# A change to a kernel

A Trainium2 kernel in raw Bass. Each change is traced through the code before it is run; then its result is given, and at the end why.

## The inputs

From the reference program:

~~~python
kernel_name = 'mk_seq_postln_d1_jaxref_r8_6c5482'
~~~

The reference program's inputs, by name, type and shape:

~~~text
L0_attn_x: float32 [32, 256, 128]
L0_attn_W_attn: float32 [384, 128]
L0_attn_W_proj: float32 [128, 128]
L0_attn_lora_attn_A: float32 [128, 64]
L0_attn_lora_attn_B: float32 [64, 384]
L0_attn_lora_proj_A: float32 [128, 64]
L0_attn_lora_proj_B: float32 [64, 128]
L0_attn_bn_gamma: float32 [384]
L0_attn_bn_beta: float32 [384]
L0_ffn_router_ln_scale: float32 [128]
L0_ffn_router_ln_bias: float32 [128]
L0_ffn_router_w: float32 [8, 128]
L0_ffn_router_b: float32 [8]
L0_ffn_expert_ln_scale: float32 [8, 128]
L0_ffn_expert_ln_bias: float32 [8, 128]
L0_ffn_w1: float32 [8, 512, 128]
L0_ffn_b1: float32 [8, 512]
L0_ffn_w2: float32 [8, 128, 512]
L0_ffn_b2: float32 [8, 128]
~~~

## The kernel

This version passes the check below. Parts that the changes do not touch are left out, as marked.

~~~python
from contextlib import ExitStack
import concourse.bass as bass
from concourse import mybir
F32 = mybir.dt.float32
BF16 = mybir.dt.bfloat16
F16 = mybir.dt.float16
I32 = mybir.dt.int32
U32 = mybir.dt.uint32
ALU = mybir.AluOpType
ACT = mybir.ActivationFunctionType
AXX = mybir.AxisListType.X
P = 128
MASKED = -1e30
EPS_BN = 1e-5
EPS_POST = 1e-5
EPS_FFN = 1e-6
RSQRT_GUESS = float(0x5F3759DF)
RSQRT_OPS = 14
class Progress:
    def __init__(self, eng, sem):
        self.eng, self.sem, self.base, self.n = eng, sem, 0, 0
    def did(self, ins):
        ins.then_inc(self.sem, 1)
        self.n += 1
    def settle(self):
        self.eng.wait_ge(self.sem, self.base + self.n)
def wait(eng, sem, value):
    if isinstance(value, int) and value <= 0:
        return
    eng.wait_ge(sem, value)
def run_steps(eng, step, total, unroll, front, back, progress=None, per_step=0):
    loops = (total - front - back) // unroll
    for k in range(front):
        step(k, k % unroll, k // unroll, k)
    if loops:
        start = progress.n if progress else 0
        with eng.Fori(0, loops) as i:
            if progress:
                progress.base = eng.snap(i * (unroll * per_step))
            for j in range(front, front + unroll):
                step(eng.snap(i * unroll + j), j % unroll, eng.snap(i + j // unroll), None)
            if progress:
                assert progress.n - start == unroll * per_step, (progress.n - start, unroll * per_step)
        if progress:
            progress.base, progress.n = 0, start + loops * unroll * per_step
    for k in range(front + loops * unroll, total):
        step(k, k % unroll, k // unroll, k)
def build(nc, x, w_attn, w_proj, la_a, la_b, lp_a, lp_b, gamma, beta, r_ls, r_lb, r_w, r_b,
          e_ls, e_lb, w1, b1, w2, b2, out):
    NB, T, C = x.shape
    E, H, _ = w1.shape
    R = la_a.shape[1]
    HC = H // P
    NTOK = NB * T
    NT = NTOK // P
    TPB = T // P
    CAP = NTOK + P
    DUMMY = E * CAP
    NTILE = 2 * NT + E - 1 + 1
    NTILE += NTILE % 2
    assert C == P and TPB == 2
    queue = nc.dram_tensor("queue", [DUMMY + E * P, P], F32, kind="Internal").ap()
    yrows = nc.dram_tensor("yrows", [NTILE * P, P], F32, kind="Internal").ap()
    with ExitStack() as ctx:
        def sb(name, shape, dt=F32):
            return ctx.enter_context(nc.sbuf_tensor(name, shape, dt))
        def sem(name):
            return ctx.enter_context(nc.semaphore(name))
        bank = [ctx.enter_context(nc.psum_tensor(f"bank{i}", [P, 512], F32)) for i in range(8)]
# ... lines 70 to 74 left out
        oh_all = sb("oh_all", [P, NT, 2, E])
        pos_all = sb("pos_all", [P, NT, 2], I32)
# ... lines 77 to 79 left out
        def late(shape):
            n, at = 1, late_used[0]
            for d in shape[1:]:
                n *= d
            late_used[0] += n
            assert late_used[0] <= NTOK
            names = "abcd"[:len(shape) - 1]
            return xT[:, at:at + n].rearrange(f"p ({' '.join(names)}) -> p {' '.join(names)}",
                                              **dict(zip(names, shape[1:])))
        ident = sb("ident", [P, P])
        ident_b = sb("ident_b", [P, P], BF16)
        mask_b = sb("mask_b", [P, P], BF16)
        before = sb("before", [P, P], F16)
# ... lines 93 to 98 left out
        iota_e = sb("iota_e", [P, E])
        part = sb("part", [P, 1])
        one_col = sb("one_col", [P, 1])
        s_const, s_par, s_go = sem("s_const"), sem("s_par"), sem("s_go")
        s_pe, s_dve, s_act, s_pool = sem("s_pe"), sem("s_dve"), sem("s_act"), sem("s_pool")
        CH, RING = 4, 4
        NCH = NT // CH
# ... lines 106 to 131 left out
        MT = sb("MT", [P, P])
# ... lines 133 to 139 left out
        RW = sb("RW", [P, E])
# ... lines 141 to 149 left out
        U = 4
        xTs = sb("xTs", [P, 2, T])
        zT = sb("zT", [P, 2, T])
        vs = sb("vs", [P, U, TPB, P])
        nmax, rsum = sb("nmax", [P, 2, TPB]), sb("rsum", [P, U, TPB])
        rinv = sb("rinv", [P, 2, TPB])
        pr = sb("pr", [P, 2, 3, P])
        prT = sb("prT", [P, 2, 3, P])
        st6, mv = sb("st6", [P, TPB, 6]), sb("mv", [P, 2, TPB, 2])
        vv = sb("vv", [P, 2, 2, TPB])
        lnv = sb("lnv", [P, 2, 2, TPB])
        rr_all = sb("rr_all", [P, NB, 2, TPB])
        xh = sb("xh", [P, U, TPB, P])
        xhT = sb("xhT", [P, 2, TPB, P])
        mx8 = sb("mx8", [P, TPB, 8])
        ix8 = sb("ix8", [P, TPB, 8], U32)
        m_sum = sb("m_sum", [P, 2, TPB, E], F16)
        base_h = sb("base_h", [P, TPB, E], F16)
        ohc = sb("ohc", [P, TPB, 2, E])
        ohr = sb("ohr", [P, TPB, 2, E])
        pos_i = sb("pos_i", [P, U, TPB, 2], I32)
        (s_xts, s_z, s_v, s_zs, s_vs, s_sc, s_mx, s_p, s_pt, s_pts, s_y, s_xh, s_xht, s_xhts,
         s_lg, s_oh, s_rk, s_pos, s_vv, s_ln, s_rr, s_yr) = [sem(n) for n in (
            "s_xts", "s_z", "s_v", "s_zs", "s_vs", "s_sc", "s_mx", "s_p", "s_pt", "s_pts", "s_y", "s_xh",
            "s_xht", "s_xhts", "s_lg", "s_oh", "s_rk", "s_pos", "s_vv", "s_ln", "s_rr", "s_yr")]
        s_scat = [sem(f"s_scat{i}") for i in range(U)]
        cnt = sb("cnt", [P, E])
        tiles, incl, tb0 = sb("tiles", [P, E]), sb("incl", [P, E]), sb("tb0", [P, E])
        ebase = sb("ebase", [P, E])
        shift = sb("shift", [P, E + 1])
        e_iota = sb("e_iota", [1, E + 1])
# ... lines 181 to 192 left out
        gd = sb("gd", [P, NT])
        s_tot, s_tab, s_pad, s_padd, s_zero, s_gd, s_ge, s_gates = [sem(n) for n in (
            "s_tot", "s_tab", "s_pad", "s_padd", "s_zero", "s_gd", "s_ge", "s_gates")]
        XR = 4
# ... lines 197 to 214 left out
        N_PARAM = 14
        s_own_dve, s_own_pool = sem("s_own_dve"), sem("s_own_pool")
        def own_wait(eng, s_own):
            eng.sem_inc(s_own, 1)
        out_v = out.rearrange("b (j p) c -> b p j c", p=P)
        block = ctx.enter_context(nc.Block())
        @block.sync
        def _(sp):
            def load_chunk(c, slot):
                sp.dma_start(xin[:, slot, :, 0:P], x_chunks[c]).then_inc(s_xin[slot], 16)
            for c in range(RING):
                load_chunk(c, c)
            with nc.allow_non_contiguous_dma(reason="small parameters, transposed"):
                for dst, src in ((wa[:], w_attn.rearrange("(i a) c -> i a c", a=3)), (wp[:], w_proj),
# ... lines 229 to 234 left out
                    sp.dma_start(dst, src).then_inc(s_par, 16)
            sp.dma_start(b2_bc[:], b2.partition_broadcast(P)).then_inc(s_go, 16)
            with sp.Fori(1, NCH // RING) as i:
                for j in range(RING):
# ... lines 239 to 242 left out
            sp.dma_start(queue[DUMMY:DUMMY + E * P, :].rearrange("(a p) c -> p a c", p=P),
                         zeros[:, :].unsqueeze(1).to_broadcast([P, E, P])).then_inc(s_zero, 16)
            def load_expert(e, slot):
                wait(sp, s_w2t, e - 1)
                wait(sp, s_w1f, e - 1)
                sp.dma_start(w1n[:, slot], w1[e].rearrange("(k p) d -> p k d", p=P)).then_inc(s_w[slot], 16)
                sp.dma_start(w2n[:, slot], w2[e]).then_inc(s_w[slot], 16)
                sp.dma_start(b1r[:, slot], b1[e].unsqueeze(0)).then_inc(s_w[slot], 16)
            for e in range(2):
                load_expert(e, e)
# ... lines 253 to 255 left out
            for q in range(U):
                sp.wait_ge(s_scat[q], 16 * 2 * TPB * (NB // U))
            sp.wait_ge(s_padd, 16 * E)
            sp.wait_ge(s_zero, 16)
            sp.wait_ge(s_tab, 1)
            def load_rows(j, slot):
                wait(sp, s_gt, j - XR + 1)
                row = sp.value_load(tab_row[0:1, bass.ds(j, 1)], min_val=0, max_val=DUMMY + (E - 1) * P)
                sp.dma_start(xg[:, slot], queue[bass.ds(row, P), :]).then_inc(s_xg[slot], 16)
            def ffn_step(k, slot, use, known):
                if known is None or known < NTILE:
                    load_rows(k, slot)
                if known is None or known >= 4:
                    j = k - 4
                    wait(sp, s_ys, j + 1)
                    sp.dma_start(yrows[bass.ds(j * P, P), :], ysb[:, slot]).then_inc(s_yo[slot], 16)
            run_steps(sp, ffn_step, NTILE + 4, XR, 4, 4)
            def store_step(b, slot, use, known):
                wait(sp, s_os, b + 1)
                sp.dma_start(out_v[b], osb[:, slot]).then_inc(s_out[slot], 16)
# ... lines 276 to 279 left out
        def _(pool):
# ... lines 281 to 317 left out
            def scatter_step(b, q, use, known):
                wait(pool, s_pos, b + 1)
                own_wait(pool, s_own_pool)
                for t in range(TPB):
                    for c in range(2):
                        pool.indirect_dma_start(
                            out=queue, out_offset=bass.IndirectOffsetOnAxis(pos_i[:, q, t, c:c + 1], 0),
                            in_=xh[:, q, t, :], in_offset=None).then_inc(s_scat[q], 16)
            run_steps(pool, scatter_step, NB, U, 0, 0)
            pool.wait_ge(s_pad, 1)
# ... lines 328 to 330 left out
            for q in range(XR):
                n = len(range(q, NTILE, XR))
                pool.wait_ge(s_yo[q], 16 * n)
            def gather_step(b, q, use, known):
                s = q % 2
                wait(pool, s_comb, b - 1)
                pool.tensor_copy(yidx[:, s], ypos[:, bass.ds(b * TPB, TPB), :]).then_inc(s_yi, 1)
                wait(pool, s_yi, b + 1)
                own_wait(pool, s_own_pool)
                for t in range(TPB):
                    for c in range(2):
                        pool.indirect_dma_start(
                            out=gy[:, s, t, c, :], out_offset=None, in_=yrows,
                            in_offset=bass.IndirectOffsetOnAxis(yidx[:, s, t, c:c + 1], 0)).then_inc(s_gy[s], 16)
# ... lines 345 to 347 left out
        def _(pe):
# ... lines 349 to 351 left out
            def gram_zero(start):
                return mm(gram, zeros[:], xin[:, 0, 0, 0:P + 1], start=start, stop=not start)
            pe.wait_ge(s_xin[0], 16)
            gram_zero(True)
            def chunk_step(k, q, use, known):
                pe.wait_ge(s_xin[q], use * 16 + 16)
                wait(pe, s_ev[q % 2], use * 2 + q // 2)
                for t in range(CH):
                    tr(bank[q % 2][:, t * P:(t + 1) * P], xin[:, q, t, 0:P], ident[:])
                for t in range(CH):
                    last = mm(gram, xin[:, q, t, 0:P], xin[:, q, t, 0:P + 1], start=False, stop=False)
                last.then_inc(s_t1, 1)
            run_steps(pe, chunk_step, NCH, RING, RING, 0)
            gram_zero(False)
            def round_opens(r):
                wait(pe, s_fold_dve, r)
# ... lines 368 to 370 left out
            tr(bank[0][0:R, 0:P], aA[:], ident[:])
            tr(bank[0][0:R, P:2 * P], pA[:], ident[:]).then_inc(s_fold_pe, 1)
            round_opens(1)
            mm(bank[1][:, 0:3 * P], aAT[:], aB[:], start=True, stop=True)
            mm(bank[2][:, 0:P], wp[:], ident[:], start=True, stop=False)
            mm(bank[2][:, 0:P], pB[:], pAT[:], start=False, stop=True)
            mm(bank[3][0:1, 0:P], cov[:, P:P + 1], ident[:], start=True, stop=True).then_inc(s_fold_pe, 1)
            round_opens(2)
            for a in range(3):
# ... lines 380 to 385 left out
            for g in range(3):
                last = mm(bank[1][:, g * (P + 1):(g + 1) * (P + 1)], wmT[:, g * P:(g + 1) * P], cov[:],
                          start=True, stop=True)
            last.then_inc(s_fold_pe, 1)
            round_opens(4)
            mm(bank[2][:, 0:P], wn[:, 0, :], wn[:, 1, :], start=True, stop=True)
# ... lines 392 to 394 left out
            mm(bank[3][:, 2 * P:2 * P + E], rl_bc[:], rwT[:], start=True, stop=False)
            mm(bank[3][:, 2 * P:2 * P + E], inv_c[:], rb[:], start=False, stop=True).then_inc(s_fold_pe, 1)
            round_opens(5)
            def expert_step(e, q, use, known):
                pe.wait_ge(s_w[q], use * 48 + 48)
                wait(pe, s_w1c, e - 1)
                wait(pe, s_w2c, e - 1)
                for h in range(HC):
                    last = tr(bank[q][:, h * P:(h + 1) * P], w1n[:, q, h, :], ident[:])
                last.then_inc(s_w1t, 1)
                for h in range(HC):
                    last = tr(bank[2 + q][:, h * P:(h + 1) * P], w2n[:, q, h * P:(h + 1) * P], ident[:])
                last.then_inc(s_w2t, 1)
                pe.wait_ge(s_w1c, e + 1)
                pe.wait_ge(s_lbc, e + 1)
                wait(pe, s_w1o, e - 1)
                mm(bank[4 + q][:], l_bc[:, q, :], w1raw[:, q, :], start=True, stop=False)
                mm(bank[4 + q][:], inv_c[:], b1r[:, q, :], start=False, stop=True).then_inc(s_w1f, 1)
            run_steps(pe, expert_step, E, 2, 2, 0)
            pe.wait_ge(s_w2c, E)
            pe.wait_ge(s_w1o, E)
            pe.wait_ge(s_fold_dve, 5)
            tally = bank[7][:, 0:TPB * E]
            def add(t, weights, m, **kw):
                return mm(bank[7][:, t * E:(t + 1) * E], weights[:], m, skip_group_check=True, **kw)
            mm(tally, ones_h[:], base_h[:].rearrange("p t e -> p (t e)"), start=True, stop=False,
               skip_group_check=True)
            def rank_rest(s):
                for t in range(TPB):
                    add(t, not_before, m_sum[:, s, t, :], start=False, stop=False)
                return add(0, ones_h, m_sum[:, s, 1, :], start=False, stop=False)
            def z_and_v(b, s, q):
                pe.wait_ge(s_xts, b + 1)
                wait(pe, s_zs, b)
                mm(bank[0][:, 0:T], MT[:], xTs[:, s, :], start=True, stop=True).then_inc(s_z, 1)
                wait(pe, s_vs, b)
                for t in range(TPB):
                    o = bank[1][:, t * P:(t + 1) * P]
                    mm(o, ones_b[:], cv3[:], start=True, stop=False)
                    last = mm(o, xTs[:, s, t * P:(t + 1) * P], wvvT[:], start=False, stop=True)
                last.then_inc(s_v, 1)
            def attend_step(k, q, use, known):
                has = {d: known is None or 0 <= known - d < NB for d in (-1, 0, 1, 3, 4)}
                if known == 0:
                    z_and_v(0, 0, 0)
                if has[0]:
                    b, s = k, q % 2
                    pe.wait_ge(s_zs, b + 1)
                    wait(pe, s_p, b - 1)
                    sc = bank[2 + s]
                    mm(sc[:, 0:P], ident_b[:], mask_b[:], start=True, stop=False)
                    mm(sc[:, 0:P], zT[:, s, 0:P], xTs[:, s, 0:P], start=False, stop=True)
                    mm(sc[:, P:2 * P], zT[:, s, P:T], xTs[:, s, 0:P], start=True, stop=True)
                    mm(sc[:, 2 * P:3 * P], ident_b[:], mask_b[:], start=True, stop=False)
                    mm(sc[:, 2 * P:3 * P], zT[:, s, P:T], xTs[:, s, P:T], start=False,
                       stop=True).then_inc(s_sc, 1)
                if has[4]:
                    b, s = k - 4, q % 2
                    pe.wait_ge(s_xhts, b + 1)
                    for t in range(TPB):
                        last = mm(bank[6][:, T + t * E:T + (t + 1) * E], xhT[:, s, t, :], RW[:],
                                  start=True, stop=True)
                    last.then_inc(s_lg, 1)
                if has[1]:
                    b, s = k - 1, (q - 1) % 2
                    pe.wait_ge(s_p, b + 1)
                    wait(pe, s_pts, b)
                    for n in range(3):
                        last = tr(bank[4][:, n * P:(n + 1) * P], pr[:, s, n, :], ident[:])
                    last.then_inc(s_pt, 1)
                if has[-1]:
                    z_and_v(k + 1, (q + 1) % 2, q + 1)
                if has[1]:
                    b, s = k - 1, (q - 1) % 2
                    pe.wait_ge(s_pts, b + 1)
                    pe.wait_ge(s_vs, b + 1)
                    wait(pe, s_yr, b)
                    v0, v1 = vs[:, (q - 1) % U, 0, :], vs[:, (q - 1) % U, 1, :]
                    mm(bank[5][:, 0:P], prT[:, s, 0, :], v0, start=True, stop=True)
                    mm(bank[5][:, P:T], prT[:, s, 1, :], v0, start=True, stop=False)
                    mm(bank[5][:, P:T], prT[:, s, 2, :], v1, start=False, stop=True).then_inc(s_y, 1)
                if has[4]:
                    b, s = k - 4, q % 2
                    pe.wait_ge(s_oh, b + 1)
                    wait(pe, s_pos, b)
                    if known is None or known > 4:
                        rank_rest(1 - s)
                    add(0, before, m_sum[:, s, 0, :], start=False, stop=False)
                    add(1, ones_h, m_sum[:, s, 0, :], start=False, stop=False)
                    add(1, before, m_sum[:, s, 1, :], start=False, stop=False).then_inc(s_rk, 1)
                if has[3]:
                    b = k - 3
                    pe.wait_ge(s_xh, b + 1)
                    wait(pe, s_xhts, b)
                    wait(pe, s_oh, b)
                    for t in range(TPB):
                        last = tr(bank[6][:, t * P:(t + 1) * P], xh[:, (q - 3) % U, t, :], ident[:])
                    last.then_inc(s_xht, 1)
            run_steps(pe, attend_step, NB + 4, U, 5, 4)
            pe.wait_ge(s_pos, NB)
            rank_rest((NB - 1) % 2).then_inc(s_tot, 1)
            pe.wait_ge(s_tab, 1)
            def ffn_step(k, q, use, known):
                if known is None or known < NTILE:
                    pe.wait_ge(s_xg[q], use * 16 + 16)
                    wait(pe, s_gts, k - 1)
                    tr(bank[q % 2][:, 0:P], xg[:, q, :], ident[:]).then_inc(s_gt, 1)
                if known is None or 0 <= known - 1 < NTILE:
                    j, s = k - 1, (q - 1) % 2
                    pe.wait_ge(s_gts, j + 1)
                    pe.wait_ge(s_w1s, j + 1)
                    wait(pe, s_hs, j - 1)
                    for h in range(HC):
                        last = mm(bank[2 + s][:, h * P:(h + 1) * P], w1c[:, s, h * P:(h + 1) * P], xgT[:, s, :],
                                  start=True, stop=True)
                    last.then_inc(s_h, 1)
                if known is None or 0 <= known - 2 < NTILE:
                    j, s = k - 2, q % 2
                    e = pe.value_load(tab_e[0:1, bass.ds(j, 1)], min_val=0, max_val=E - 1)
                    pe.wait_ge(s_hs, j + 1)
                    wait(pe, s_ys, j - 1)
                    for h in range(HC):
                        last = mm(bank[4 + s][:, 0:P], hs[:, s, h, :],
                                  w2T[:, bass.ds(e, 1), h, :].rearrange("p a d -> p (a d)"),
                                  start=(h == 0), stop=(h == HC - 1))
                    last.then_inc(s_yy, 1)
            run_steps(pe, ffn_step, NTILE + 2, XR, 4, 2)
        @block.scalar
        def _(act):
            def cp(out_, in_, bias=0.0):
                return act.activation(out_, in_, ACT.Identity, bias=bias)
            act.wait_ge(s_const, 1)
            with act.Fori(0, NCH // 2) as i:
                act.wait_ge(s_t1, i * 2 + 1)
                cp(xT[:, bass.ds(i * (2 * CH * P), CH * P)], bank[0][:]).then_inc(s_ev[0], 1)
            def expert_step(e, q, use, known):
                act.wait_ge(s_w1t, e + 1)
                wait(act, s_w1o, e - 1)
                cp(w1raw[:, q, :], bank[q][:]).then_inc(s_w1c, 1)
                act.wait_ge(s_w2t, e + 1)
                cp(w2T[:, bass.ds(e, 1), :, :].rearrange("p a h d -> p (a h d)"), bank[2 + q][:]).then_inc(s_w2c, 1)
            run_steps(act, expert_step, E, 2, 2, 0)
            act.preload_act_table_set("natural_log_exp_and_others")
# ... lines 538 to 540 left out
            def copy_xT(b, s):
                wait(act, s_sc, b - 1)
                cp(xTs[:, s, :], xT[:, bass.ds(b * T, T)]).then_inc(s_xts, 1)
            def copy_z_v(b, q):
                act.wait_ge(s_z, b + 1)
                wait(act, s_sc, b - 1)
                cp(zT[:, q % 2, :], bank[0][:, 0:T], bias=u_z[:]).then_inc(s_zs, 1)
                act.wait_ge(s_v, b + 1)
                wait(act, s_y, b - U + 1)
                cp(vs[:, q % U].rearrange("p t c -> p (t c)"), bank[1][:, 0:T]).then_inc(s_vs, 1)
            def attend_step(k, q, use, known):
                has = {d: known is None or 0 <= known - d < NB for d in (-2, -1, 0, 1, 3, 4)}
                if known == 0:
                    copy_xT(0, 0)
                    copy_xT(1, 1)
                    copy_z_v(0, 0)
                if has[4]:
                    b, s = k - 4, q % 2
                    act.wait_ge(s_xht, b + 1)
                    wait(act, s_lg, b - 1)
                    cp(xhT[:, s].rearrange("p t c -> p (t c)"), bank[6][:, 0:T], bias=one_col[:]).then_inc(s_xhts, 1)
                if has[3]:
                    b, s = k - 3, (q - 3) % 2
                    act.wait_ge(s_vv, b + 1)
                    act.activation(lnv[:, s], vv[:, s], ACT.Ln).then_inc(s_ln, 1)
                    act.wait_ge(s_ln, b + 1)
                    act.activation(rr_all[:, bass.ds(b, 1), :, :].rearrange("p a n t -> p (a n) t"), lnv[:, s], ACT.Exp,
                                   scale=-0.5).then_inc(s_rr, 1)
                if has[0]:
                    b, s = k, q % 2
                    act.wait_ge(s_mx, b + 1)
                    wait(act, s_pt, b - 1)
                    wait(act, s_yr, b - U + 1)
                    act.activation(pr[:, s, 0, :], bank[2 + s][:, 0:P], ACT.Exp, bias=nmax[:, s, 0:1],
                                   accum_out=rsum[:, q % U, 0:1])
                    act.activation(pr[:, s, 1:3, :].rearrange("p t c -> p (t c)"), bank[2 + s][:, P:3 * P], ACT.Exp,
                                   bias=nmax[:, s, 1:2], accum_out=rsum[:, q % U, 1:2]).then_inc(s_p, 1)
                if has[1]:
                    b, s = k - 1, (q - 1) % 2
                    act.wait_ge(s_pt, b + 1)
                    wait(act, s_y, b - 1)
                    cp(prT[:, s].rearrange("p t c -> p (t c)"), bank[4][:, 0:3 * P]).then_inc(s_pts, 1)
                if has[-1]:
                    copy_z_v(k + 1, q + 1)
                if has[-2]:
                    copy_xT(k + 2, q % 2)
            run_steps(act, attend_step, NB + 4, U, 5, 4)
            act.wait_ge(s_gd, 1)
            act.activation(gates[:, :, 1], gd[:], ACT.Exp).then_inc(s_ge, 1)
            def ffn_step(k, q, use, known):
                if known is None or known < NTILE:
                    act.wait_ge(s_gt, k + 1)
                    wait(act, s_h, k - 1)
                    cp(xgT[:, q % 2, :], bank[q % 2][:, 0:P], bias=one_col[:]).then_inc(s_gts, 1)
                if known is None or 0 <= known - 1 < NTILE:
                    j, s = k - 1, (q - 1) % 2
                    act.wait_ge(s_h, j + 1)
                    wait(act, s_yy, j - 1)
                    act.activation(hs[:, s].rearrange("p h t -> p (h t)"), bank[2 + s][:], ACT.Gelu).then_inc(s_hs, 1)
            run_steps(act, ffn_step, NTILE + 1, 2, 4, 1)
        @block.vector
        def _(v):
            pg = Progress(v, s_dve)
            def op(ins):
                pg.did(ins)
# ... lines 606 to 620 left out
            with v.Fori(0, NCH // 2) as i:
                v.wait_ge(s_t1, i * 2 + 2)
                v.tensor_copy(xT[:, bass.ds(i * (2 * CH * P) + CH * P, CH * P)], bank[1][:]).then_inc(s_ev[1], 1)
            v.wait_ge(s_fold_pe, 1)
            v.wait_ge(s_par, 16 * N_PARAM)
# ... lines 626 to 690 left out
            v.sem_inc(s_fold_dve, 1)
            def expert_step(e, q, use, known):
                wait(v, s_w1f, e - 1)
                v.tensor_scalar(l_bc[:, q, :], ones[:], el_d[:, bass.ds(e, 1)], None, ALU.mult).then_inc(s_lbc, 1)
                v.wait_ge(s_w1f, e + 1)
                v.scalar_tensor_tensor(out=w1T[:, bass.ds(e, 1), :].rearrange("p a h -> p (a h)"),
                                       in0=w1raw[:, q, :], scalar=els[:, bass.ds(e, 1)], in1=bank[4 + q][:],
                                       op0=ALU.mult, op1=ALU.add).then_inc(s_w1o, 1)
            run_steps(v, expert_step, E, 2, 2, 0)
            v.wait_ge(s_cp1, NCH)
            lgb = bank[6][:, T:T + TPB * E].rearrange("p (t e) -> p t e", e=E)
            rkb = bank[7][:, 0:TPB * E].rearrange("p (t e) -> p t e", e=E)
            def x_row(b, t):
                return x_all[:, bass.ds(b * TPB + t, 1), :].rearrange("p a c -> p (a c)")
            def attend_step(k, q, use, known):
                has = {d: known is None or 0 <= known - d < NB for d in (0, 1, 2, 3, 4)}
                if has[0]:
                    b, s = k, q % 2
                    v.wait_ge(s_sc, b + 1)
                    wait(v, s_p, b - 1)
                    v.tensor_reduce(nmax[:, s, 0:1], bank[2 + s][:, 0:P], AXX, ALU.max, negate=True)
                    v.tensor_reduce(nmax[:, s, 1:2], bank[2 + s][:, P:3 * P], AXX, ALU.max,
                                    negate=True).then_inc(s_mx, 1)
                b2, q2, s2 = k - 2, (q - 2) % U, q % 2
                b4, q4, s4 = k - 4, q, q % 2
                if has[2]:
                    v.wait_ge(s_y, b2 + 1)
                    for t in range(TPB):
                        last = v.scalar_tensor_tensor(
                            out=x_row(b2, t), in0=bank[5][:, t * P:(t + 1) * P], scalar=rinv[:, s2, t:t + 1],
                            in1=x_row(b2, t), op0=ALU.mult, op1=ALU.add)
                    last.then_inc(s_yr, 1)
                if has[4]:
                    v.wait_ge(s_lg, b4 + 1)
                    own_wait(v, s_own_dve)
                    for t in range(TPB):
                        op(v.max(mx8[:, t, :], lgb[:, t, :]))
                    pg.settle()
                    op(v.tensor_tensor(gd[:, bass.ds(b4 * TPB, TPB)], mx8[:, :, 1], mx8[:, :, 0], ALU.subtract))
                    for t in range(TPB):
                        op(v.max_index(ix8[:, t, :], mx8[:, t, :], lgb[:, t, :]))
                if has[2]:
                    if not has[4]:
                        v.wait_ge(s_yr, b2 + 1)
                    for t in range(TPB):
                        op(v.bn_stats(st6[:, t, :], x_row(b2, t)))
                pg.settle()
                if has[4]:
                    op(v.tensor_tensor(ohc[:], iota_e[:].unsqueeze(1).to_broadcast([P, TPB * 2, E]),
                                       ix8[:, :, 0:2].unsqueeze(3).to_broadcast([P, TPB, 2, E]), ALU.is_equal))
                if has[1]:
                    v.wait_ge(s_p, k)
                    op(v.reciprocal(rinv[:, (q - 1) % 2, :], rsum[:, (q - 1) % U, :]))
                if has[2]:
                    for t in range(TPB):
                        op(v.bn_aggr(mv[:, s2, t, :], st6[:, t, :]))
                pg.settle()
                if has[4]:
                    v.tensor_tensor(m_sum[:, s4], ohc[:, :, 0, :], ohc[:, :, 1, :], ALU.add).then_inc(s_oh, 1)
                if has[2]:
                    op(v.tensor_scalar(vv[:, s2, 0, :], mv[:, s2, :, 1], EPS_POST, None, ALU.add))
                    v.tensor_scalar(vv[:, s2, 1, :], mv[:, s2, :, 1], 1.0 + EPS_FFN, EPS_POST * EPS_FFN, ALU.mult,
                                    ALU.add).then_inc(s_vv, 1)
                if has[4]:
                    op(v.tensor_copy(oh_all[:, bass.ds(b4 * TPB, TPB), :, :], ohc[:]))
                if has[3]:
                    b, slot = k - 3, (q - 3) % U
                    v.wait_ge(s_rr, b + 1)
                    wait(v, s_scat[slot], (use if q == 3 else use - 1) * (16 * 2 * TPB))
                    for t in range(TPB):
                        last = v.tensor_scalar(xh[:, slot, t, :], x_row(b, t), mv[:, (q - 3) % 2, t, 0:1],
                                               rr_all[:, bass.ds(b, 1), 1, t], ALU.subtract, ALU.mult)
                    last.then_inc(s_xh, 1)
                if has[4]:
                    v.wait_ge(s_rk, b4 + 1)
                    op(v.tensor_tensor(ohr[:], ohc[:], rkb.unsqueeze(2).to_broadcast([P, TPB, 2, E]), ALU.mult))
                    pg.settle()
                    with nc.allow_low_precision(reason="whole numbers below 2**24"):
                        op(v.tensor_reduce(pos_all[:, bass.ds(b4 * TPB, TPB), :], ohr[:], AXX, ALU.add))
                        v.tensor_reduce(pos_i[:, q4], ohr[:], AXX, ALU.add).then_inc(s_pos, 1)
            PER_STEP = 2 + 3 + 2 + 1 + 1 + 2 + 1 + 1 + 2
            run_steps(v, attend_step, NB + 4, U, 8, 4, progress=pg, per_step=PER_STEP)
            v.sem_inc(s_gd, 1)
            v.wait_ge(s_tot, 1)
            ends = bank[7][:, 0:E]
            op(v.tensor_scalar(padf[:], ends, part[:], None, ALU.add))
            op(v.tensor_tensor(cnt[:], ends, ebase[:], ALU.subtract))
            pg.settle()
# ... lines 779 to 825 left out
            v.wait_ge(s_go, 16)
            def ffn_step(k, q, use, known):
                if known is None or known < NTILE:
                    e = v.value_load(tab_e[0:1, bass.ds(k, 1)], min_val=0, max_val=E - 1)
                    wait(v, s_h, k - 1)
                    v.tensor_copy(w1c[:, q % 2, :], w1T[:, bass.ds(e, 1), :].rearrange("p a h -> p (a h)")
                                  ).then_inc(s_w1s, 1)
                if known is None or 0 <= known - 2 < NTILE:
                    j, s, slot = k - 2, q % 2, (q - 2) % XR
                    e = v.value_load(tab_e[0:1, bass.ds(j, 1)], min_val=0, max_val=E - 1)
                    v.wait_ge(s_yy, j + 1)
                    wait(v, s_yo[slot], (use if q >= 2 else use - 1) * 16)
                    v.tensor_tensor(ysb[:, slot, :], bank[4 + s][:, 0:P],
                                    b2_bc[:, bass.ds(e, 1), :].rearrange("p a c -> p (a c)"), ALU.add
                                    ).then_inc(s_ys, 1)
            run_steps(v, ffn_step, NTILE + 2, XR, 6, 2)
            def comb_step(b, q, use, known):
                s = q % 2
                for t in range(TPB):
                    op(v.tensor_scalar(acc[:, s, t, :], x_all[:, bass.ds(b * TPB + t, 1), :].rearrange("p a c -> p (a c)"),
                                       rr_all[:, bass.ds(b, 1), 0, t], None, ALU.mult))
                pg.settle()
                v.wait_ge(s_gy[s], (use * 2 + q // 2) * 64 + 64)
                for c in range(2):
                    for t in range(TPB):
# ... lines 851 to 858 left out
                pg.settle()
                own_wait(v, s_own_dve)
                for t in range(TPB):
                    op(v.bn_aggr(mv7[:, t, :], st7[:, t, :]))
# ... lines 863 to 865 left out
                rsqrt(r7[:], v7[:], t7i[:], t7[:])
                wait(v, s_out[q], use * 16)
                v.tensor_scalar(osb[:, q, 0, :], acc[:, s, 0, :], mv7[:, 0, 0:1], r7[:, 0:1], ALU.subtract, ALU.mult)
                v.tensor_scalar(osb[:, q, 1, :], acc[:, s, 1, :], mv7[:, 1, 0:1], r7[:, 1:2], ALU.subtract,
                                ALU.mult).then_inc(s_os, 1)
            run_steps(v, comb_step, NB, 4, 4, 0, progress=pg, per_step=11 + RSQRT_OPS)
NAMES = ("x", "W_attn", "W_proj", "lora_attn_A", "lora_attn_B", "lora_proj_A", "lora_proj_B", "bn_gamma", "bn_beta")
FFN_NAMES = ("router_ln_scale", "router_ln_bias", "router_w", "router_b", "expert_ln_scale", "expert_ln_bias",
             "w1", "b1", "w2", "b2")
def kernel(**inputs):
# ... lines 876 to 880 left out
    for name in ["L0_attn_" + n for n in NAMES] + ["L0_ffn_" + n for n in FFN_NAMES]:
        a = np.ascontiguousarray(inputs[name])
        arrays[name] = a
        args.append(nc.dram_tensor(name, a.shape, mybir.dt.from_np(a.dtype), kind="ExternalInput").ap())
    shape = inputs["L0_attn_x"].shape
    out = nc.dram_tensor("out", shape, F32, kind="ExternalOutput").ap()
# ... lines 887 to 890 left out
~~~

## The check

Each version is built for the chip and then run in the instruction-level simulator with its race detector on. The run must end, and the outputs must be finite and agree with the reference within bounds. A version can fail by a data race, a semaphore race, a deadlock, NaN or inf, wrong values, a read of memory that it has not written, or a refusal by the build. The simulator fills memory that was never written with NaN and refuses most reads of bytes that still belong to an earlier tile.

## Change 1, to the kernel above

~~~diff
--- before.py
+++ after.py
@@ -165,13 +165,12 @@
         ix8 = sb("ix8", [P, TPB, 8], U32)
         m_sum = sb("m_sum", [P, 2, TPB, E], F16)
         base_h = sb("base_h", [P, TPB, E], F16)
-        ohc = sb("ohc", [P, TPB, 2, E])
         ohr = sb("ohr", [P, TPB, 2, E])
         pos_i = sb("pos_i", [P, U, TPB, 2], I32)
         (s_xts, s_z, s_v, s_zs, s_vs, s_sc, s_mx, s_p, s_pt, s_pts, s_y, s_xh, s_xht, s_xhts,
-         s_lg, s_oh, s_rk, s_pos, s_vv, s_ln, s_rr, s_yr) = [sem(n) for n in (
+         s_lg, s_oh, s_rk, s_pos, s_vv, s_ln, s_rr, s_yr, s_lr) = [sem(n) for n in (
             "s_xts", "s_z", "s_v", "s_zs", "s_vs", "s_sc", "s_mx", "s_p", "s_pt", "s_pts", "s_y", "s_xh",
-            "s_xht", "s_xhts", "s_lg", "s_oh", "s_rk", "s_pos", "s_vv", "s_ln", "s_rr", "s_yr")]
+            "s_xht", "s_xhts", "s_lg", "s_oh", "s_rk", "s_pos", "s_vv", "s_ln", "s_rr", "s_yr", "s_lr")]
         s_scat = [sem(f"s_scat{i}") for i in range(U)]
         cnt = sb("cnt", [P, E])
         tiles, incl, tb0 = sb("tiles", [P, E]), sb("incl", [P, E]), sb("tb0", [P, E])
@@ -415,6 +414,7 @@
             pe.wait_ge(s_w1o, E)
             pe.wait_ge(s_fold_dve, 5)
             tally = bank[7][:, 0:TPB * E]
+            logits = bank[5][:, T:T + TPB * E]
             def add(t, weights, m, **kw):
                 return mm(bank[7][:, t * E:(t + 1) * E], weights[:], m, skip_group_check=True, **kw)
             mm(tally, ones_h[:], base_h[:].rearrange("p t e -> p (t e)"), start=True, stop=False,
@@ -433,28 +433,20 @@
                     mm(o, ones_b[:], cv3[:], start=True, stop=False)
                     last = mm(o, xTs[:, s, t * P:(t + 1) * P], wvvT[:], start=False, stop=True)
                 last.then_inc(s_v, 1)
+            def scores(b, s):
+                pe.wait_ge(s_zs, b + 1)
+                wait(pe, s_p, b - 1)
+                sc = bank[2 + s]
+                mm(sc[:, 0:P], ident_b[:], mask_b[:], start=True, stop=False)
+                mm(sc[:, 0:P], zT[:, s, 0:P], xTs[:, s, 0:P], start=False, stop=True)
+                mm(sc[:, P:2 * P], zT[:, s, P:T], xTs[:, s, 0:P], start=True, stop=True)
+                mm(sc[:, 2 * P:3 * P], ident_b[:], mask_b[:], start=True, stop=False)
+                mm(sc[:, 2 * P:3 * P], zT[:, s, P:T], xTs[:, s, P:T], start=False, stop=True).then_inc(s_sc, 1)
             def attend_step(k, q, use, known):
-                has = {d: known is None or 0 <= known - d < NB for d in (-1, 0, 1, 3, 4)}
+                has = {d: known is None or 0 <= known - d < NB for d in (-1, 1, 3, 4)}
                 if known == 0:
                     z_and_v(0, 0, 0)
-                if has[0]:
-                    b, s = k, q % 2
-                    pe.wait_ge(s_zs, b + 1)
-                    wait(pe, s_p, b - 1)
-                    sc = bank[2 + s]
-                    mm(sc[:, 0:P], ident_b[:], mask_b[:], start=True, stop=False)
-                    mm(sc[:, 0:P], zT[:, s, 0:P], xTs[:, s, 0:P], start=False, stop=True)
-                    mm(sc[:, P:2 * P], zT[:, s, P:T], xTs[:, s, 0:P], start=True, stop=True)
-                    mm(sc[:, 2 * P:3 * P], ident_b[:], mask_b[:], start=True, stop=False)
-                    mm(sc[:, 2 * P:3 * P], zT[:, s, P:T], xTs[:, s, P:T], start=False,
-                       stop=True).then_inc(s_sc, 1)
-                if has[4]:
-                    b, s = k - 4, q % 2
-                    pe.wait_ge(s_xhts, b + 1)
-                    for t in range(TPB):
-                        last = mm(bank[6][:, T + t * E:T + (t + 1) * E], xhT[:, s, t, :], RW[:],
-                                  start=True, stop=True)
-                    last.then_inc(s_lg, 1)
+                    scores(0, 0)
                 if has[1]:
                     b, s = k - 1, (q - 1) % 2
                     pe.wait_ge(s_p, b + 1)
@@ -464,15 +456,33 @@
                     last.then_inc(s_pt, 1)
                 if has[-1]:
                     z_and_v(k + 1, (q + 1) % 2, q + 1)
+                if has[3]:
+                    b = k - 3
+                    pe.wait_ge(s_xh, b + 1)
+                    wait(pe, s_xhts, b)
+                    for t in range(TPB):
+                        last = tr(bank[6][:, t * P:(t + 1) * P], xh[:, (q - 3) % U, t, :], ident[:])
+                    last.then_inc(s_xht, 1)
+                if has[-1]:
+                    scores(k + 1, (q + 1) % 2)
                 if has[1]:
                     b, s = k - 1, (q - 1) % 2
                     pe.wait_ge(s_pts, b + 1)
                     pe.wait_ge(s_vs, b + 1)
                     wait(pe, s_yr, b)
+                    wait(pe, s_lr, b - 2)
                     v0, v1 = vs[:, (q - 1) % U, 0, :], vs[:, (q - 1) % U, 1, :]
                     mm(bank[5][:, 0:P], prT[:, s, 0, :], v0, start=True, stop=True)
                     mm(bank[5][:, P:T], prT[:, s, 1, :], v0, start=True, stop=False)
                     mm(bank[5][:, P:T], prT[:, s, 2, :], v1, start=False, stop=True).then_inc(s_y, 1)
+                if has[3]:
+                    b, s = k - 3, (q - 3) % 2
+                    pe.wait_ge(s_xhts, b + 1)
+                    wait(pe, s_lr, b)
+                    for t in range(TPB):
+                        last = mm(logits[:, t * E:(t + 1) * E], xhT[:, s, t, :], RW[:],
+                                  start=True, stop=True)
+                    last.then_inc(s_lg, 1)
                 if has[4]:
                     b, s = k - 4, q % 2
                     pe.wait_ge(s_oh, b + 1)
@@ -482,14 +492,6 @@
                     add(0, before, m_sum[:, s, 0, :], start=False, stop=False)
                     add(1, ones_h, m_sum[:, s, 0, :], start=False, stop=False)
                     add(1, before, m_sum[:, s, 1, :], start=False, stop=False).then_inc(s_rk, 1)
-                if has[3]:
-                    b = k - 3
-                    pe.wait_ge(s_xh, b + 1)
-                    wait(pe, s_xhts, b)
-                    wait(pe, s_oh, b)
-                    for t in range(TPB):
-                        last = tr(bank[6][:, t * P:(t + 1) * P], xh[:, (q - 3) % U, t, :], ident[:])
-                    last.then_inc(s_xht, 1)
             run_steps(pe, attend_step, NB + 4, U, 5, 4)
             pe.wait_ge(s_pos, NB)
             rank_rest((NB - 1) % 2).then_inc(s_tot, 1)
@@ -549,23 +551,11 @@
                 wait(act, s_y, b - U + 1)
                 cp(vs[:, q % U].rearrange("p t c -> p (t c)"), bank[1][:, 0:T]).then_inc(s_vs, 1)
             def attend_step(k, q, use, known):
-                has = {d: known is None or 0 <= known - d < NB for d in (-2, -1, 0, 1, 3, 4)}
+                has = {d: known is None or 0 <= known - d < NB for d in (-2, -1, 0, 1, 2, 3)}
                 if known == 0:
                     copy_xT(0, 0)
                     copy_xT(1, 1)
                     copy_z_v(0, 0)
-                if has[4]:
-                    b, s = k - 4, q % 2
-                    act.wait_ge(s_xht, b + 1)
-                    wait(act, s_lg, b - 1)
-                    cp(xhT[:, s].rearrange("p t c -> p (t c)"), bank[6][:, 0:T], bias=one_col[:]).then_inc(s_xhts, 1)
-                if has[3]:
-                    b, s = k - 3, (q - 3) % 2
-                    act.wait_ge(s_vv, b + 1)
-                    act.activation(lnv[:, s], vv[:, s], ACT.Ln).then_inc(s_ln, 1)
-                    act.wait_ge(s_ln, b + 1)
-                    act.activation(rr_all[:, bass.ds(b, 1), :, :].rearrange("p a n t -> p (a n) t"), lnv[:, s], ACT.Exp,
-                                   scale=-0.5).then_inc(s_rr, 1)
                 if has[0]:
                     b, s = k, q % 2
                     act.wait_ge(s_mx, b + 1)
@@ -582,9 +572,21 @@
                     cp(prT[:, s].rearrange("p t c -> p (t c)"), bank[4][:, 0:3 * P]).then_inc(s_pts, 1)
                 if has[-1]:
                     copy_z_v(k + 1, q + 1)
+                if has[3]:
+                    b, s = k - 3, (q - 3) % 2
+                    act.wait_ge(s_xht, b + 1)
+                    wait(act, s_lg, b - 1)
+                    cp(xhT[:, s].rearrange("p t c -> p (t c)"), bank[6][:, 0:T], bias=one_col[:]).then_inc(s_xhts, 1)
                 if has[-2]:
                     copy_xT(k + 2, q % 2)
-            run_steps(act, attend_step, NB + 4, U, 5, 4)
+                if has[2]:
+                    b, s = k - 2, q % 2
+                    act.wait_ge(s_vv, b + 1)
+                    act.activation(lnv[:, s], vv[:, s], ACT.Ln).then_inc(s_ln, 1)
+                    act.wait_ge(s_ln, b + 1)
+                    act.activation(rr_all[:, bass.ds(b, 1), :, :].rearrange("p a n t -> p (a n) t"), lnv[:, s], ACT.Exp,
+                                   scale=-0.5).then_inc(s_rr, 1)
+            run_steps(act, attend_step, NB + 3, U, 5, 3)
             act.wait_ge(s_gd, 1)
             act.activation(gates[:, :, 1], gd[:], ACT.Exp).then_inc(s_ge, 1)
             def ffn_step(k, q, use, known):
@@ -698,12 +700,17 @@
                                        op0=ALU.mult, op1=ALU.add).then_inc(s_w1o, 1)
             run_steps(v, expert_step, E, 2, 2, 0)
             v.wait_ge(s_cp1, NCH)
-            lgb = bank[6][:, T:T + TPB * E].rearrange("p (t e) -> p t e", e=E)
+            lgb = bank[5][:, T:T + TPB * E].rearrange("p (t e) -> p t e", e=E)
             rkb = bank[7][:, 0:TPB * E].rearrange("p (t e) -> p t e", e=E)
             def x_row(b, t):
                 return x_all[:, bass.ds(b * TPB + t, 1), :].rearrange("p a c -> p (a c)")
             def attend_step(k, q, use, known):
-                has = {d: known is None or 0 <= known - d < NB for d in (0, 1, 2, 3, 4)}
+                has = {d: known is None or 0 <= known - d < NB for d in (0, 1, 2, 3, 4, 5)}
+                b2, q2, s2 = k - 2, (q - 2) % U, q % 2
+                b4, s4 = k - 4, q % 2
+                b5, q5 = k - 5, (q - 5) % U
+                def one_hots(b):
+                    return oh_all[:, bass.ds(b * TPB, TPB), :, :]
                 if has[0]:
                     b, s = k, q % 2
                     v.wait_ge(s_sc, b + 1)
@@ -711,48 +718,6 @@
                     v.tensor_reduce(nmax[:, s, 0:1], bank[2 + s][:, 0:P], AXX, ALU.max, negate=True)
                     v.tensor_reduce(nmax[:, s, 1:2], bank[2 + s][:, P:3 * P], AXX, ALU.max,
                                     negate=True).then_inc(s_mx, 1)
-                b2, q2, s2 = k - 2, (q - 2) % U, q % 2
-                b4, q4, s4 = k - 4, q, q % 2
-                if has[2]:
-                    v.wait_ge(s_y, b2 + 1)
-                    for t in range(TPB):
-                        last = v.scalar_tensor_tensor(
-                            out=x_row(b2, t), in0=bank[5][:, t * P:(t + 1) * P], scalar=rinv[:, s2, t:t + 1],
-                            in1=x_row(b2, t), op0=ALU.mult, op1=ALU.add)
-                    last.then_inc(s_yr, 1)
-                if has[4]:
-                    v.wait_ge(s_lg, b4 + 1)
-                    own_wait(v, s_own_dve)
-                    for t in range(TPB):
-                        op(v.max(mx8[:, t, :], lgb[:, t, :]))
-                    pg.settle()
-                    op(v.tensor_tensor(gd[:, bass.ds(b4 * TPB, TPB)], mx8[:, :, 1], mx8[:, :, 0], ALU.subtract))
-                    for t in range(TPB):
-                        op(v.max_index(ix8[:, t, :], mx8[:, t, :], lgb[:, t, :]))
-                if has[2]:
-                    if not has[4]:
-                        v.wait_ge(s_yr, b2 + 1)
-                    for t in range(TPB):
-                        op(v.bn_stats(st6[:, t, :], x_row(b2, t)))
-                pg.settle()
-                if has[4]:
-                    op(v.tensor_tensor(ohc[:], iota_e[:].unsqueeze(1).to_broadcast([P, TPB * 2, E]),
-                                       ix8[:, :, 0:2].unsqueeze(3).to_broadcast([P, TPB, 2, E]), ALU.is_equal))
-                if has[1]:
-                    v.wait_ge(s_p, k)
-                    op(v.reciprocal(rinv[:, (q - 1) % 2, :], rsum[:, (q - 1) % U, :]))
-                if has[2]:
-                    for t in range(TPB):
-                        op(v.bn_aggr(mv[:, s2, t, :], st6[:, t, :]))
-                pg.settle()
-                if has[4]:
-                    v.tensor_tensor(m_sum[:, s4], ohc[:, :, 0, :], ohc[:, :, 1, :], ALU.add).then_inc(s_oh, 1)
-                if has[2]:
-                    op(v.tensor_scalar(vv[:, s2, 0, :], mv[:, s2, :, 1], EPS_POST, None, ALU.add))
-                    v.tensor_scalar(vv[:, s2, 1, :], mv[:, s2, :, 1], 1.0 + EPS_FFN, EPS_POST * EPS_FFN, ALU.mult,
-                                    ALU.add).then_inc(s_vv, 1)
-                if has[4]:
-                    op(v.tensor_copy(oh_all[:, bass.ds(b4 * TPB, TPB), :, :], ohc[:]))
                 if has[3]:
                     b, slot = k - 3, (q - 3) % U
                     v.wait_ge(s_rr, b + 1)
@@ -761,15 +726,56 @@
                         last = v.tensor_scalar(xh[:, slot, t, :], x_row(b, t), mv[:, (q - 3) % 2, t, 0:1],
                                                rr_all[:, bass.ds(b, 1), 1, t], ALU.subtract, ALU.mult)
                     last.then_inc(s_xh, 1)
+                if has[2]:
+                    v.wait_ge(s_y, b2 + 1)
+                    for t in range(TPB):
+                        last = v.scalar_tensor_tensor(
+                            out=x_row(b2, t), in0=bank[5][:, t * P:(t + 1) * P], scalar=rinv[:, s2, t:t + 1],
+                            in1=x_row(b2, t), op0=ALU.mult, op1=ALU.add)
+                    last.then_inc(s_yr, 1)
+                if has[5]:
+                    v.wait_ge(s_rk, b5 + 1)
+                    op(v.tensor_tensor(ohr[:], one_hots(b5), rkb.unsqueeze(2).to_broadcast([P, TPB, 2, E]), ALU.mult))
                 if has[4]:
-                    v.wait_ge(s_rk, b4 + 1)
-                    op(v.tensor_tensor(ohr[:], ohc[:], rkb.unsqueeze(2).to_broadcast([P, TPB, 2, E]), ALU.mult))
-                    pg.settle()
+                    v.wait_ge(s_lg, b4 + 1)
+                    own_wait(v, s_own_dve)
+                    for t in range(TPB):
+                        op(v.max(mx8[:, t, :], lgb[:, t, :]))
+                pg.settle()
+                if has[5]:
                     with nc.allow_low_precision(reason="whole numbers below 2**24"):
-                        op(v.tensor_reduce(pos_all[:, bass.ds(b4 * TPB, TPB), :], ohr[:], AXX, ALU.add))
-                        v.tensor_reduce(pos_i[:, q4], ohr[:], AXX, ALU.add).then_inc(s_pos, 1)
-            PER_STEP = 2 + 3 + 2 + 1 + 1 + 2 + 1 + 1 + 2
-            run_steps(v, attend_step, NB + 4, U, 8, 4, progress=pg, per_step=PER_STEP)
+                        op(v.tensor_reduce(pos_all[:, bass.ds(b5 * TPB, TPB), :], ohr[:], AXX, ALU.add))
+                        v.tensor_reduce(pos_i[:, q5], ohr[:], AXX, ALU.add).then_inc(s_pos, 1)
+                if has[4]:
+                    for t in range(TPB):
+                        op(v.max_index(ix8[:, t, :], mx8[:, t, :], lgb[:, t, :]))
+                    v.tensor_tensor(gd[:, bass.ds(b4 * TPB, TPB)], mx8[:, :, 1], mx8[:, :, 0],
+                                    ALU.subtract).then_inc(s_lr, 1)
+                if has[2]:
+                    if not has[4]:
+                        v.wait_ge(s_yr, b2 + 1)
+                    for t in range(TPB):
+                        op(v.bn_stats(st6[:, t, :], x_row(b2, t)))
+                pg.settle()
+                if has[4]:
+                    op(v.tensor_tensor(one_hots(b4), iota_e[:].unsqueeze(1).unsqueeze(1).to_broadcast([P, TPB, 2, E]),
+                                       ix8[:, :, 0:2].unsqueeze(3).to_broadcast([P, TPB, 2, E]), ALU.is_equal))
+                if has[1]:
+                    v.wait_ge(s_p, k)
+                    op(v.reciprocal(rinv[:, (q - 1) % 2, :], rsum[:, (q - 1) % U, :]))
+                if has[2]:
+                    for t in range(TPB):
+                        op(v.bn_aggr(mv[:, s2, t, :], st6[:, t, :]))
+                pg.settle()
+                if has[4]:
+                    v.tensor_tensor(m_sum[:, s4], oh_all[:, bass.ds(b4 * TPB, TPB), 0, :],
+                                    oh_all[:, bass.ds(b4 * TPB, TPB), 1, :], ALU.add).then_inc(s_oh, 1)
+                if has[2]:
+                    op(v.tensor_scalar(vv[:, s2, 0, :], mv[:, s2, :, 1], EPS_POST, None, ALU.add))
+                    v.tensor_scalar(vv[:, s2, 1, :], mv[:, s2, :, 1], 1.0 + EPS_FFN, EPS_POST * EPS_FFN, ALU.mult,
+                                    ALU.add).then_inc(s_vv, 1)
+            PER_STEP = 1 + 2 + 1 + 2 + 2 + 1 + 1 + 2 + 1
+            run_steps(v, attend_step, NB + 5, U, 8, 5, progress=pg, per_step=PER_STEP)
             v.sem_inc(s_gd, 1)
             v.wait_ge(s_tot, 1)
             ends = bank[7][:, 0:E]
~~~

### Trace

1. The hunks, in order.
 - `ohc` is dropped and semaphore `s_lr` is added.
 - PE names `logits = bank[5][:, T:T + TPB * E]`. Logits were in bank 6.
 - PE `scores(b, s)` is factored out. Block 0's scores run at k=0, and step k then issues scores k+1.
 - PE transposes of `xh` (bank 6) move before the scores and lose the `s_oh` wait. The y matmuls (bank 5) gain `wait(pe, s_lr, b - 2)`. Logits run for block k-3.
 - ACT: `xhT` copy at distance 3, Ln/Exp at distance 2, total NB+3, back 3.
 - DVE: `lgb` is in bank 5, `xh` is moved early, one-hots go straight into `oh_all`, positions are at distance 5, `s_lr` is on `gd`, and PER_STEP, total and back change.

2. Does PER_STEP match? The `op` calls in one full step are `ohr` 1, `max` 2, `pos_all` 1, `max_index` 2, `bn_stats` 2, one-hot 1, reciprocal 1, `bn_aggr` 2 and `vv` 1, for a sum of 13. The constant is 1+2+1+2+2+1+1+2+1 = 13, so the assertion in `run_steps` holds.

3. Loop ranges. DVE has (NB+5-13)//4 = (NB-8)//4 loops starting at step 8, with k-5 ≥ 3. With NB a multiple of 4 the loop ends at NB-1, so every `has` is true there. ACT has (NB+3-8)//4, the same NB-5 over 4 as before; its last looped step is NB-4, so `copy_xT(k + 2)` reaches NB-2. PE keeps 5 and 4, and `scores(k + 1)` in the loop reaches NB-3. The drain steps use `known`, so the bounds hold.

4. Can the new order deadlock? Take a middle trip, k=10.
 - PE transposes block 7 after `s_xh` ≥ 8, from DVE step 10. That DVE step first needs `s_sc` ≥ 11 (scores 10, PE step 9) and `s_rr` ≥ 8 (ACT step 9, which needs `s_vv` ≥ 8 from DVE step 9).
 - PE scores 11 need `s_zs` ≥ 12. ACT copies z 11 before its `xhT` copy, and z 11 precedes the transposes on PE.
 - PE y 9 needs `s_yr` ≥ 9 (DVE step 10 reads y 8, issued in PE step 9) and `s_lr` ≥ 7 (DVE step 10, block 6, whose logits are from PE step 9).
 - PE rank 6 needs `s_oh` ≥ 7 and `s_pos` ≥ 6, both from DVE step 10. That DVE step needs only `s_rk` ≥ 6, from PE step 9.
 No edge comes back. At k=0..3 the later parts are simply off. At the end DVE step NB+4 produces position NB-1 after `s_rk` = NB from PE step NB+3, and PE then passes `pe.wait_ge(s_pos, NB)`.

5. DVE's own read-after-write. The Trainium skill's VectorE page says a following op can read stale data without a wait.
 - `mx8` is written by `max`, settled, then read by `max_index` and `gd`.
 - `ix8` is settled before the one-hot op, and `oh_all` before `m_sum`. `ohr` is settled before the two reduces.
 - `x_row` is written by `scalar_tensor_tensor`. In a step with has[4] the settle on the later `max` ops precedes `bn_stats`; otherwise `s_yr` is waited for.
 - `mv` from step k-1 was settled in that step before `xh` reads it.
 These close.

6. Buffer reuse.
 - `m_sum[:, s4]` at step k replaces block k-6. PE's last read of that block is `rank_rest` in rank k-5, and DVE has already waited for `s_rk` ≥ k-4.
 - `pos_i` slot (k-5)%4 replaces block k-9. DVE step k-2 waited for that slot's scatter before writing `xh` of block k-5.
 - `vv[:, k%2]` replaces block k-4. Its Ln precedes `s_rr` ≥ k-2, waited for earlier in the same step.
 - `xhT` reuse is held by `wait(act, s_lg, b - 1)`.
 Each has a closing line.

7. New operand legality. `iota_e` unsqueezed twice has shape [P,1,1,E], broadcast to [P,TPB,2,E], and `one_hots(b4)` has the same shape. Each op has at most one PSUM tensor input (`rkb` or `lgb`). No `ohc` remains in the printed lines; lines 779 to 825 are left out and not guessed at.

8. Bank 6 without the `s_oh` wait. Its only users in this phase are now the PE transposes and the ACT copy. `wait(pe, s_xhts, b)` stops the next transpose until the copy is done, so dropping `s_oh` is sound there.

9. Bank 5 now holds both y and the logits. The `start=True` of the logits clears bits of the whole bank, but the y group is closed before and reopened with `start=True` after. Data is not cleared. The values survive.

10. Bank 5, DVE reading logits against PE writing y. At k=10 logits 7 are written after y 9. DVE reads them in step 11 after `s_lg` ≥ 8. The next PE write to the bank is y 10, which waits for `s_lr` ≥ 8, released by `gd` of block 7, after both `max_index`. That pair is ordered.

11. Bank 5, DVE reading y against PE writing logits. PE at k=10 ends y 9 with `.then_inc(s_y, 1)`, value 10. Next on PE come `pe.wait_ge(s_xhts, b + 1)` (≥ 8) and `wait(pe, s_lr, b)` (≥ 7), and then the logits matmuls into bank 5. DVE step 11 does `v.wait_ge(s_y, b2 + 1)` (≥ 10) and reads `bank[5][:, t * P:(t + 1) * P]`. Does anything make the logits wait for this read? That would need `s_yr` ≥ 10. PE's last `s_yr` wait before the logits is `wait(pe, s_yr, b)` with b=9, which covers y 8 only. `s_lr` ≥ 7 is from DVE step 10, before the read.

12. Does anything make the read wait for the logits? DVE step 11 before the read waits for `s_sc` ≥ 12 (scores 11, ahead of y 9 on PE), `s_p` ≥ 10, `s_rr` ≥ 9 and an old scatter. `s_rr` = 9 comes from ACT step 10, after the `xhT` copy of block 7; that copy releases the logits but does not show they have run. `s_rk` ≥ 7 and `s_lg` ≥ 8 are waited for only after the read. So neither direction has an edge.

13. Do disjoint columns excuse it? y uses 0:T and logits T:T+TPB*E, on all partitions of one bank. The Trainium skill's PSUM page says TensorE writing while VectorE touches the same bank and quadrant collides even at disjoint columns, and that ordering must be by bank and quadrant. By likely timing the logits finish first, since ACT still has the xT copy, Ln and Exp before `s_rr`; no wait enforces that. The pair recurs from k=3 (logits 0 against the read of y 2) through k=NB (logits NB-3 against y NB-1).

14. Weighing: deadlock, counts, stale reads and buffer reuse all close. The open place is the logits write in bank 5 beside DVE's read of y in the same bank, which no semaphore orders. A detector that works from ordering would report it as a bank conflict; one that needs actual overlap in time could let the version through with correct values. The forecast is a data race on bank 5.

Verdict before the run: it fails with a data race (chance of passing: 35 in 100).

### Result

The version failed with a data race.

~~~text
PsumBankConflict: PSUM bank conflict (core 0): DVE READ(bank5) and the earlier PE WRITE(bank5) both use PSUM bank 5, partitions 0-31, and nothing orders them: the earlier instruction is PE instruction #306 and engine DVE is only synchronized with PE instructions through #304.
Prior Instruction I-1015 :  PE Matmult out=[dt.float32@bank5_set+264:[[512, 128], [1, 8]]] in=[dt.float32@RW_set:[[8, 128], [1, 8]], dt.float32@xhT_set+128:[[512, 128], [1, 128]]] start_tensor_calc=True stop_tensor_calc=True tile_size=(128, 128) tile_position=(0, 0)  update:S[s_lg]++1
Current Instruction I-2578 : DVE TensorScalarPtr wait:S[s_y]>=3 out=[dt.float32@x_all_set+512:[[8192, 128], [1, 128]]] in=[dt.float32@bank5_set:[[512, 128], [1, 128]], dt.float32@rinv_set:[[4, 128], [1, 1]], dt.float32@x_all_set+512:[[8192, 128], [1, 128]]] op0=AluOpType.mult reverse0=False op1=AluOpType.add reverse1=False apply_transpose=False is_tensor_scalar_addr=False is_scalar_tensor_tensor=True is_tensor_tensor_scan=False negate_second_output=False 
~~~

## Trying a fix

Steps 11 and 12 found this fault. PE #306 is the second logits matmul of block 0 (`bank5_set+264`), behind y 2 on PE; the DVE read of y 2 waits `S[s_y]>=3`, which reaches only #304. The repair puts logits before y, behind the previous y's read.

~~~diff
--- before.py
+++ after.py
@@ -466,4 +466,13 @@
                 if has[-1]:
                     scores(k + 1, (q + 1) % 2)
+                if has[3]:
+                    b, s = k - 3, (q - 3) % 2
+                    pe.wait_ge(s_xhts, b + 1)
+                    wait(pe, s_yr, b + 2 if known is None else min(b + 2, NB))
+                    wait(pe, s_lr, b)
+                    for t in range(TPB):
+                        last = mm(logits[:, t * E:(t + 1) * E], xhT[:, s, t, :], RW[:],
+                                  start=True, stop=True)
+                    last.then_inc(s_lg, 1)
                 if has[1]:
                     b, s = k - 1, (q - 1) % 2
@@ -476,12 +485,4 @@
                     mm(bank[5][:, P:T], prT[:, s, 1, :], v0, start=True, stop=False)
                     mm(bank[5][:, P:T], prT[:, s, 2, :], v1, start=False, stop=True).then_inc(s_y, 1)
-                if has[3]:
-                    b, s = k - 3, (q - 3) % 2
-                    pe.wait_ge(s_xhts, b + 1)
-                    wait(pe, s_lr, b)
-                    for t in range(TPB):
-                        last = mm(logits[:, t * E:(t + 1) * E], xhT[:, s, t, :], RW[:],
-                                  start=True, stop=True)
-                    last.then_inc(s_lg, 1)
                 if has[4]:
                     b, s = k - 4, q % 2
~~~

Logits k-3 now wait for the read of y k-2, and `s_y` for y k-1 also covers those logits before DVE reads either. The next y and logits wait through `s_lr`. The new `s_yr` wait comes from DVE step k, which needs only earlier PE steps or parts before the logits, and `min` stops it at NB in the drain. A second fault elsewhere, hidden by the first, remains the main risk. Chance of passing: 85 in 100.

The patched version passed the check.

The run confirms that the missing order between the logits write and DVE's read of y was the fault; the patched version was not run on a chip. The patch cures it. It gives up y running ahead of the `xhT` copy: y now stands behind `pe.wait_ge(s_xhts, b + 1)`. From k=4 on, `s_lr` already implies the new `s_yr` wait. The forecast's "needs only earlier PE steps" is too narrow: DVE also waits for `s_rr` from ACT and `s_scat` from Pool.

## Why change 1 failed

The deciding rule, stated by the message and by the Trainium skill's PSUM page, is that two engines on one bank and quadrant must be ordered, even at disjoint columns. In the passing kernel the logits were in bank 6, so the read of y met no logits write in bank 5.

On a chip an overlap would raise `PSUM_COLLISION` and spoil the read; how often it would overlap is not run.

The trace in hindsight. Steps 11 and 12 decided it, and step 13's first case, logits 0 against y 2, is the reported pair.

Step 4 is false where it says the DVE step "needs only `s_rk` ≥ 6": DVE step 10 also waits for `s_sc` >= 11, `s_p` >= 10, `s_rr` >= 8, `s_y` >= 9 and `s_lg` >= 7, and for an old scatter. The PE and ACT counts are met from PE step 9 or ACT step 9 or earlier, so no cycle follows.

The result settles step 14's doubt: the detector objects because nothing orders the pair. Step 13's "likely timing" was a guess; the message does call the logits write the earlier of this pair, but no semaphore enforced that order. Step 7 left lines 779 to 825 open; the verdict did not use them. The patched version keeps the logits in bank 5, so sharing the bank was not itself the fault.

To carry over. When a change moves a matmul output into a PSUM bank that another engine also uses, check that a wait orders each access by that engine before or after every matmul that writes the same bank and quadrant, since disjoint columns do not separate them. A wait for one matmul does not cover a later one.
